# Two gated cross-attention layers, each followed by a routed expert layer

A Trainium2 kernel in raw Bass, and a series of changes to it. Each change is traced through the code, then its result is given.

The kernel keeps 32 token tiles in `x_all` and works on them in 8 groups of 4, through two gated cross-attention parts, each followed by a routed expert part. Every engine runs its own list of parts, and within a part `pipeline` calls `step(a, m, t)` so that up to three groups are in flight: one being prepared, one in its main work, one being finished. In the expert parts PE multiplies into PSUM banks `Z`, `SBC`, `Y` and `MISC`, ACT applies the nonlinearity and makes the high halves, and DVE scales the hidden values in two-slot buffers and makes the low halves. `product3` sums three products of high and low halves for precision. Ordering between engines, and between many instructions of one engine, comes from explicit semaphore counts, most of them computed from the group and chunk number, as by `at` and `before`.

## The inputs

The reference program's inputs, by name, type and shape:

~~~text
x: float32 [32, 128, 128]
ctx_1024: float32 [32, 77, 128]
mask_SxS2_bk1: bool [128, 77]
g_xattn: float32 [2]
g_ffn: float32 [2]
L0_xattn_w_q: float32 [128, 128]
L0_xattn_w_k: float32 [128, 128]
L0_xattn_w_v: float32 [128, 128]
L0_ffn_Wg: float32 [128, 8]
L0_ffn_W1: float32 [8, 128, 256]
L0_ffn_b1: float32 [8, 256]
L0_ffn_W2: float32 [8, 256, 128]
L0_ffn_b2: float32 [8, 128]
L1_xattn_wq: float32 [128, 128]
L1_xattn_bq: float32 [128]
L1_xattn_wk: float32 [128, 128]
L1_xattn_bk: float32 [128]
L1_xattn_wv: float32 [128, 128]
L1_xattn_bv: float32 [128]
L1_xattn_wo: float32 [128, 128]
L1_xattn_bo: float32 [128]
L1_ffn_W_gate_router: float32 [128, 8]
L1_ffn_expert_bias: float32 [8]
L1_ffn_Wg: float32 [8, 128, 96]
L1_ffn_Wu: float32 [8, 128, 96]
L1_ffn_Wd: float32 [8, 96, 128]
L1_ffn_Wg_s: float32 [128, 96]
L1_ffn_Wu_s: float32 [128, 96]
L1_ffn_Wd_s: float32 [96, 128]
~~~

## The kernel

This version passes the check below. Parts that the changes do not touch are left out, as marked.

~~~python
from contextlib import ExitStack
import concourse.bass as bass
from concourse import mybir
F32 = mybir.dt.float32
F32R = mybir.dt.float32r
BF16 = mybir.dt.bfloat16
F16 = mybir.dt.float16
U8 = mybir.dt.uint8
ALU = mybir.AluOpType
ACT = mybir.ActivationFunctionType
AX = mybir.AxisListType
P = 128
D = 128
NB = 32
TG = 4
NG = NB // TG
GT = TG * P
S2 = 77
SK = 78
GK = TG * SK
E = 8
HC = 2
F1 = 96
FC = 7
NH = 16
DH = 8
HQ = 4
NC4 = NH // HQ
LAG = 3
VW = 10
EPS = 1e-5
EPS_ROUTE = 1e-20
MASK_FILL = -998244352.0
TAKEN = -3.0e38
HALF_RANGE = 10.397207708399179
class Group:
    def __init__(self, i, c):
        self.i, self.c, self.parity = i, c, c % 2
    def at(self, n, k):
        return n * self.c + k if self.i is None else self.i * (2 * n) + (n * self.c + k)
    def pair(self, n, k):
        return n * (self.c // 2) + k if self.i is None else self.i * n + (n * (self.c // 2) + k)
    def tiles(self):
        return bass.ds(self.at(TG, 0), TG)
    def tile(self, t):
        return bass.ds(self.at(TG, t), 1)
    def cols(self, n):
        return bass.ds(self.at(n, 0), n)
# ... lines 49 to 57 left out
    def __init__(self, eng, sem, g, n):
        self.eng, self.sem, self.g, self.n, self.k = eng, sem, g, n, 0
# ... lines 60 to 67 left out
    def end(self):
        assert self.k == self.n, (self.k, self.n)
WIDTH = dict(wg0=P, b2=P, sel0=E * P, w1=E * HC * P, w2=E * HC * P, wq=NC4 * P, wg1=P, sel1=FC * P,
             wgu=2 * FC * P, wd=FC * P)
WCOL, NW = {}, 0
# ... lines 73 to 75 left out
WPIECE = NW // NG
assert WPIECE * NG == NW and WCOL["wg0"][1] <= WPIECE
def flamingo_kernel(nc, x, ctxT, mask, gates, ident_in, part_in, rank_in, weights, wq0, wk0, wv0T,
# ... lines 79 to 81 left out
    def sb(name, shape, dt=F32):
        return scope[0].enter_context(nc.sbuf_tensor(name, shape, dt))
    def new_scope():
        if scope[0] is not ctx:
            scope[0].close()
        scope[0] = ExitStack()
    def sem(name):
        return ctx.enter_context(nc.semaphore(name))
    with ctx:
        psum = ctx.enter_context(nc.psum_tensor("psum", [P, 8, 512], F32))
# ... lines 92 to 115 left out
        def wpart(name):
            c0, c1 = WCOL[name]
            return w_hi[:, c0:c1], w_lo[:, c0:c1]
# ... lines 119 to 181 left out
        class LayerNorm:
            def __init__(self, name, t_bank, bufs, to_split=True, dst=None):
# ... lines 184 to 187 left out
                self.t_ready = sem(f"{name}_transposed")
                self.hi_done = sem(f"{name}_high_done")
                self.lo_done = sem(f"{name}_low_done")
                self.chain = sem(f"{name}_dve_chain")
                self.pchain = sem(f"{name}_pool_chain")
            def dve_stats(self, v, g):
                st, m, _, _, _ = self.bufs
                p = g.parity
                link = Link(v, self.chain, g, 1)
                for t in range(TG):
                    ins = v.bn_stats(st[:, p, t, :], x_all[:, g.tile(t), :])
                link(ins, wait_apart)
                for t in range(TG):
                    ins = v.bn_aggr(m[:, p, t, :], st[:, p, t, :])
                ins.then_inc(self.stats_ready, 1)
# ... lines 203 to 209 left out
            def dve_norm(self, v, g):
                _, m, _, rs, xo = self.bufs
                p = g.parity
                v.wait_ge(self.rstd_ready, g.at(1, 1))
                for t in range(TG):
                    ins = v.tensor_scalar(xo[:, p, t, :], x_all[:, g.tile(t), :], m[:, p, t, 0:1],
                                          rs[:, p, t:t + 1], ALU.subtract, ALU.mult)
                ins.then_inc(self.xn_ready, 1)
            def pe_transpose(self, pe, g):
                xo = self.bufs[4]
                pe.wait_ge(self.xn_ready, g.at(1, 1))
                for t in range(TG):
                    ins = pe.transpose(self.bank[:, t * P:(t + 1) * P], xo[:, g.parity, t, :], ident[:])
                ins.then_inc(self.t_ready, 1)
            def act_high(self, a, g):
                a.wait_ge(self.t_ready, g.at(1, 1))
                if self.split:
                    o = xh[:, g.cols(1), :]
                    a.activation(o, self.bank.rearrange("p (a c) -> p a c", a=1), ACT.Copy).then_inc(self.hi_done, 1)
                else:
                    a.activation(self.dst[:, g.parity, :], self.bank, ACT.Copy).then_inc(self.hi_done, 1)
            def dve_low(self, v, g):
                v.wait_ge(self.hi_done, g.at(1, 1))
                v.tensor_tensor(xl[:, g.cols(1), :], self.bank.rearrange("p (a c) -> p a c", a=1),
                                xh[:, g.cols(1), :].bitcast(F32), ALU.subtract).then_inc(self.lo_done, 1)
        class RouterLogits:
            def __init__(self, name, ln, wh, wl, lt_bank, lg_bank):
                self.ln, self.wh, self.wl, self.lt_bank, self.lg_bank = ln, wh, wl, lt_bank, lg_bank
                self.lt_ready = sem(f"{name}_logits_t")
                self.lt_copied = sem(f"{name}_logits_t_copied")
                self.lg_ready = sem(f"{name}_logits_ready")
                self.lg_copied = sem(f"{name}_logits_copied")
            def pe_product(self, pe, g):
                pe.wait_ge(self.ln.lo_done, g.at(1, 1))
                h, l = xh[:, g.cols(1), :], xl[:, g.cols(1), :]
                o = self.lt_bank.rearrange("p (a c) -> p a c", a=1)
# ... lines 246 to 248 left out
            def act_copy(self, a, g):
                a.wait_ge(self.lt_ready, g.at(1, 1))
                a.activation(lt_s[:, g.parity, :], self.lt_bank, ACT.Copy).then_inc(self.lt_copied, 1)
            def pe_transpose(self, pe, g):
                pe.wait_ge(self.lt_copied, g.at(1, 1))
                for t in range(TG):
                    ins = pe.transpose(self.lg_bank[:, t * P:(t + 1) * P],
                                       lt_s[:, g.parity, t * P:(t + 1) * P], ident[:])
                ins.then_inc(self.lg_ready, 1)
            def dve_copy(self, v, g):
                v.wait_ge(self.lg_ready, g.at(1, 1))
                v.tensor_copy(logits[:, g.tiles(), :],
                              self.lg_bank.rearrange("p (t e) -> p t e", t=TG)[:, :, 0:E]).then_inc(self.lg_copied, 1)
        def product3(pe, o, wh, wl, h, l, start=True, stop=True):
            pe.matmul(o, wh, h, start=start, stop=False)
            pe.matmul(o, wh, l, start=False, stop=False)
            return pe.matmul(o, wl, h, start=False, stop=stop)
        def sp_setup(sp):
            xv = x.rearrange("b p d -> p b d")
            half = NB // 2
            sp.dma_start(x_all[:, 0:half, :], xv[:, 0:half, :]).then_inc(s_x[0], 16)
            for n, (dst, src) in enumerate(small):
                sp.dma_start(dst, src).then_inc(s_small, 16)
            sp.dma_start(x_all[:, half:NB, :], xv[:, half:NB, :]).then_inc(s_x[1], 16)
        sp_parts.append(sp_setup)
        def pool_setup(q):
            q.memset(half_neg[:], -0.5).then_inc(s_pool, 1)
            q.wait_ge(s_pool, 1)
# ... lines 277 to 279 left out
            def link(ins):
                k[0] += 1
                ins.then_inc(s_dvec, 1)
                v.wait_ge(s_dvec, k[0])
# ... lines 284 to 296 left out
        def act_setup(a):
            a.wait_ge(s_small, 16 * len(small))
            a.activation(tg[:], gate_in[:], ACT.Tanh).then_inc(s_tanh, 1)
            a.wait_ge(s_m0, 1)
            a.activation(w_m0[:], bank[0][:, 0:P], ACT.Copy).then_inc(s_m0e, 1)
        act_parts.append(act_setup)
        def pe_setup(pe):
            pe.wait_ge(s_small, 16 * len(small))
            pe.matmul(bank[0][:, 0:P], w_wk0[:], w_wq0[:], start=True, stop=True).then_inc(s_m0, 1)
            pe.wait_ge(s_dve_setup, 1)
            pe.wait_ge(s_m0e, 1)
        pe_parts.append(pe_setup)
        def pool_split(q, a):
            raw, cols = stage[:, a.parity, :], a.cols(WPIECE)
            wait_apart(q, s_dma[a.parity], a.pair(16, 16))
            q.tensor_copy(w_hi[:, cols], raw).then_inc(s_split_hi, 1)
            q.wait_ge(s_split_hi, a.at(1, 1))
            q.tensor_tensor(w_lo[:, cols], raw, w_hi[:, cols].bitcast(F32), ALU.subtract).then_inc(s_split, 1)
# ... lines 315 to 323 left out
        A = with_a
# ... lines 325 to 345 left out
        def pool_a(q):
            def step(a, m, t):
                if t:
                    ln1.pool_rstd(q, t)
                if a:
                    ln0.pool_rstd(q, a)
                    pool_split(q, a)
            pipeline(q, step)
        pool_parts.append(pool_a)
        def pe_a(pe):
            def step(a, m, t):
                if m:
                    p = m.parity
                    pe.wait_ge(ln0.hi_done, m.at(1, 1))
                    pe.wait_ge(a_k_done, m.at(1, 1))
                    if not (m.i is None and m.c == 0):
                        pe.wait_ge(a_sub, m.at(1, 0))
                    for b in range(TG):
# ... lines 364 to 366 left out
                if a:
                    p = a.parity
                    first = a.i is None and a.c == 0
                    pe.wait_ge(a_ctx[p], a.pair(16, 16))
                    if not first:
                        pe.wait_ge(a_k_done, a.at(1, 0))
                        pe.wait_ge(a_v_done, a.at(1, 0))
                        pe.wait_ge(ln0.hi_done, a.at(1, 0))
                    pe.matmul(bank[1][:, 0:GK], w_m0[:], ctxg[:, p, :], start=True, stop=True).then_inc(a_k_ready, 1)
                    for b in range(TG):
# ... lines 377 to 380 left out
                if m:
                    p = m.parity
                    pe.wait_ge(a_exp, m.at(1, 1))
                    if not (m.i is None and m.c == 0):
                        pe.wait_ge(a_pt_done, m.at(1, 0))
                    for b in range(TG):
# ... lines 387 to 390 left out
                if m:
                    p = m.parity
                    pe.wait_ge(a_pt_done, m.at(1, 1))
                    pe.wait_ge(a_v_done, m.at(1, 1))
                    if not (m.i is None and m.c == 0):
                        pe.wait_ge(a_res, m.at(1, 0))
                    for b in range(TG):
# ... lines 398 to 427 left out
        def dve_a(v):
# ... lines 429 to 431 left out
            def step(a, m, t):
                if t:
                    p = t.parity
                    v.wait_ge(a_o_ready, t.at(1, 1))
                    for b in range(TG):
                        ins = v.scalar_tensor_tensor(
                            out=x_all[:, t.tile(b), :], in0=bank[5][:, b * P:(b + 1) * P].rearrange("p (a c) -> p a c", a=1),
                            scalar=A["rg"][:, p, b:b + 1], in1=x_all[:, t.tile(b), :], op0=ALU.mult, op1=ALU.add)
# ... lines 440 to 454 left out
                if a:
                    if not (a.i is None and a.c < 2):
                        v.wait_ge(ln0.t_ready, a.at(1, -1))
                    ln0.dve_norm(v, a)
# ... lines 459 to 475 left out
            def link(ins):
                k[0] += 1
                ins.then_inc(s_rchain, 1)
                v.wait_ge(s_rchain, k[0])
            def bc(t):
                return t[:].unsqueeze(2).broadcast_to([P, NB, E])
            rankb = rank[:].unsqueeze(1).broadcast_to([P, NB, E])
            def pick(values, best, onehot):
                link(v.tensor_reduce(best[:], values, AX.X, ALU.max))
                link(v.tensor_tensor(rt["pick"][:], values, bc(best), ALU.is_ge))
                link(v.tensor_tensor(rt["tmp"][:], rt["pick"][:], rankb, ALU.mult))
                link(v.tensor_reduce(r1["c"][:], rt["tmp"][:], AX.X, ALU.max))
                link(v.tensor_tensor(onehot, rt["tmp"][:], bc(r1["c"]), ALU.is_equal))
# ... lines 489 to 525 left out
        def dve_route0(v):
            v.wait_ge(lg0.lg_copied, NG)
            links_used[0] = dve_route(v, 0, 0, 0, rt_b, r1)
        dve_parts.append(dve_route0)
        def act_route0(a):
            a.wait_ge(s_ract, 1)
            a.activation(r1["e"][:], r1["d"][:], ACT.Exp, bias=zero_col[:, 0:1]).then_inc(s_re, 1)
        act_parts.append(act_route0)
        B = dict(hr=sb("b_hr", [P, 2, HC, GT]), hs=sb("b_hs", [P, 2, HC, GT]),
                 hh=sb("b_hh", [P, 2, HC, GT], F32R), hl=sb("b_hl", [P, 2, HC, GT], F32R),
                 y=sb("b_y", [P, 2, GT]))
        class ExpertPass:
            def __init__(self, name, n, y):
# ... lines 539 to 546 left out
                self.scaled = sem(f"{name}_hidden_scaled")
                self.hi_done = sem(f"{name}_hidden_high")
                self.lo_done = sem(f"{name}_hidden_low")
                self.used = sem(f"{name}_hidden_used")
                self.y_done = sem(f"{name}_y_copied")
                self.yt_ready = sem(f"{name}_y_transposed")
                self.res = sem(f"{name}_residual_done")
            def first(self, g):
                return g.i is None and g.c == 0
            def before(self, eng, s, g, k, back):
                if g.i is None and self.n * g.c + k - back < 0:
                    return
                eng.wait_ge(s, g.at(self.n, k - back + 1))
            def prev(self, m, t, k, back=1):
                return (m, k - back) if k >= back else (t, self.n + k - back)
            def dve_place(self, v, a):
                p = a.parity
                if not (a.i is None and a.c < 2):
                    v.wait_ge(self.st_ready, a.at(1, -1))
                v.tensor_copy(ss[:, p, :, 0:E], sc_h[:, a.tiles(), :].bitcast(F32))
                v.tensor_copy(ss[:, p, :, 32:32 + E], sc_l[:, a.tiles(), :].bitcast(F32)).then_inc(self.ss_ready, 1)
            def pe_place(self, pe, a, misc):
                pe.wait_ge(self.ss_ready, a.at(1, 1))
                for b in range(TG):
                    ins = pe.transpose(misc[:, b * P:(b + 1) * P], ss[:, a.parity, b, :], ident[:])
                ins.then_inc(self.st_ready, 1)
            def act_place(self, a_, a, misc):
                a_.wait_ge(self.st_ready, a.at(1, 1))
                a_.activation(st[:, a.parity, :], misc, ACT.Copy).then_inc(self.st_done, 1)
            def act_high(self, a_, g, k):
                self.before(a_, self.scaled, g, k, 0)
                self.before(a_, self.used, g, k, 2)
                q = (self.n * g.c + k) % 2
                a_.activation(*self.high(q), ACT.Copy).then_inc(self.hi_done, 1)
            def dve_low(self, v, g, k):
                self.before(v, self.hi_done, g, k, 0)
                q = (self.n * g.c + k) % 2
                o, i0, i1 = self.low(q)
                v.tensor_tensor(o, i0, i1, ALU.subtract).then_inc(self.lo_done, 1)
            def act_y(self, a_, t, ybank):
                a_.wait_ge(self.used, t.at(self.n, self.n))
                a_.activation(self.y[:, t.parity, :], ybank, ACT.Copy).then_inc(self.y_done, 1)
            def pe_y(self, pe, t, misc):
                pe.wait_ge(self.y_done, t.at(1, 1))
                for b in range(TG):
                    ins = pe.transpose(misc[:, b * P:(b + 1) * P], self.y[:, t.parity, b * P:(b + 1) * P], ident[:])
                ins.then_inc(self.yt_ready, 1)
            def dve_residual(self, v, t, misc):
                v.wait_ge(self.yt_ready, t.at(1, 1))
                xt = x_all[:, t.tiles(), :]
                v.tensor_tensor(xt, misc.rearrange("p (b c) -> p b c", b=TG), xt, ALU.add).then_inc(self.res, 1)
                wait_apart(v, self.res, t.at(1, 1))
        Z, SBC, Y, MISC = [bank[0:2], bank[2:4]], [bank[4], bank[5]], bank[6], bank[7]
# ... lines 600 to 604 left out
        def w1s(w, e, c):
            return w[:, (e * HC + c) * P:(e * HC + c + 1) * P]
        def pe_b(pe):
            pe.wait_ge(s_split, NG)
            pe.wait_ge(ln1.lo_done, NG)
            def up(g, e):
                q = e % 2
# ... lines 612 to 621 left out
            def down(g, e):
                q = e % 2
                if e == 0:
                    if not xb.first(g):
                        pe.wait_ge(xb.y_done, g.at(1, 0))
                    pe.matmul(Y, b2h, st[:, g.parity, :], start=True, stop=False)
                    pe.matmul(Y, b2l, st[:, g.parity, :], start=False, stop=False)
                xb.before(pe, xb.lo_done, g, e, 0)
                for c in range(HC):
                    ins = product3(pe, Y, w1s(w2h, e, c), w1s(w2l, e, c), Bb["hh"][:, q, c, :], Bb["hl"][:, q, c, :],
                                   start=False, stop=(e == E - 1 and c == HC - 1))
                ins.then_inc(xb.used, 1)
            def place(a):
                xb.pe_place(pe, a, MISC)
            def y_back(a, t):
                if a:
                    pe.wait_ge(xb.st_done, a.at(1, 1))
                elif not xb.first(t):
                    pe.wait_ge(ln2.lo_done, t.at(1, 0))
                xb.pe_y(pe, t, MISC)
            def step(a, m, t):
                for e in range(E if m else LAG):
                    if m:
                        up(m, e)
                    g, k = xb.prev(m, t, e, LAG)
                    if g:
                        down(g, k)
                    if m and e == 1 and a:
                        place(a)
                    if m and e == 4 and t:
                        y_back(a, t)
                    if m and e == 7 and t:
                        ln2.pe_transpose(pe, t)
                if not m:
                    if a:
                        place(a)
                    if t:
                        y_back(a, t)
                        ln2.pe_transpose(pe, t)
            pipeline(pe, step)
        pe_parts.append(pe_b)
        def act_b(a_):
            def relu(g, e):
                q = e % 2
                xb.before(a_, xb.z_ready, g, e, 0)
                xb.before(a_, xb.scaled, g, e, 2)
                for c in range(HC):
                    ins = a_.activation(Bb["hr"][:, q, c, :], Z[q][c], ACT.Relu, bias=b1s[:, e, c:c + 1])
                ins.then_inc(xb.z_read, 1)
            def step(a, m, t):
                if m:
                    for e in range(E):
                        if e == LAG and t:
                            xb.act_y(a_, t, Y)
                        relu(m, e)
                        g, k = xb.prev(m, t, e)
                        if g:
                            xb.act_high(a_, g, k)
                        if e == 2 and a:
                            xb.act_place(a_, a, MISC)
                        if e == 7 and t:
                            ln2.act_high(a_, t)
                else:
                    if t:
                        xb.act_high(a_, t, E - 1)
                        xb.act_y(a_, t, Y)
                    if a:
                        xb.act_place(a_, a, MISC)
                    if t:
                        ln2.act_high(a_, t)
            pipeline(a_, step)
        act_parts.append(act_b)
        def dve_b(v):
            v.memset(ss[:], 0.0).then_inc(xb.ss_chain, 1)
            v.wait_ge(xb.ss_chain, 1)
            def scale(g, e):
                q = e % 2
                xb.before(v, xb.z_read, g, e, 0)
                xb.before(v, xb.bc_ready, g, e, 0)
                xb.before(v, xb.lo_done, g, e, 2)
                v.tensor_tensor(Bb["hs"][:, q, :, :], Bb["hr"][:, q, :, :],
                                SBC[q].unsqueeze(1).broadcast_to([P, HC, GT]), ALU.mult).then_inc(xb.scaled, 1)
            def low(g, k):
                xb.before(v, xb.used, g, k, 2)
                xb.dve_low(v, g, k)
            def step(a, m, t):
                if m:
                    for e in range(E):
                        scale(m, e)
                        g, k = xb.prev(m, t, e)
                        if g:
                            low(g, k)
                        if e == 0 and a:
                            xb.dve_place(v, a)
                        if e == 5 and t:
                            xb.dve_residual(v, t, MISC)
                            ln2.dve_stats(v, t)
                        if e == 6 and t:
                            ln2.dve_norm(v, t)
                        if e == 7 and t:
                            ln2.dve_low(v, t)
                else:
                    if a:
                        xb.dve_place(v, a)
                    if t:
                        low(t, E - 1)
                        xb.dve_residual(v, t, MISC)
                        ln2.dve_stats(v, t)
                        ln2.dve_norm(v, t)
                        ln2.dve_low(v, t)
            pipeline(v, step)
        dve_parts.append(dve_b)
        def pool_b(q):
            def step(a, m, t):
                if t:
                    ln2.pool_rstd(q, t)
            pipeline(q, step)
        pool_parts.append(pool_b)
        new_scope()
        NU = 9
        NQ = TG * NC4
        NHALF = NQ // 2
        w1_0, w1_1 = WCOL["w1"][0], WCOL["w2"][1]
        qs = w_hi[:, w1_0:w1_1].rearrange("p (a c t) -> p a c t", a=2, c=NC4)
        ks = w_lo[:, w1_0:w1_0 + 2 * NC4 * GK].rearrange("p (a c b k) -> p a c b k", a=2, c=NC4, b=TG)
        kb = sb("c_kb", [P, 2, NC4, HQ, SK], F32R)
        lowpart = sb("c_lowpart", [P, 2, GT], F32R)
        v3 = sb("c_v3", [S2, 2, TG, NH, 3, VW], BF16)
        vf = sb("c_vf", [S2, TG * D])
        vr = sb("c_vr", [S2, TG * D])
        vr2 = sb("c_vr2", [S2, TG * D])
        mx1 = sb("c_mx", [P, 2, 2 * HQ])
        sm1 = sb("c_sm", [P, 2, 2 * HQ, S2])
        pf1 = sb("c_pf", [P, 2, 2 * HQ, S2])
        ph = sb("c_ph", [S2, 2, HQ * P], F16)
        pl_ = sb("c_pl", [S2, 2, HQ * P], F16)
        o10 = sb("c_o10", [P, NH, VW])
        oi = sb("c_oi", [P, NH])
        on = sb("c_on", [P, 2, TG, D])
        ot = sb("c_ot", [P, 2, GT])
        c_ctx = [sem("c_ctx_loaded0"), sem("c_ctx_loaded1")]
        u_ready, u_act, u_read = sem("c_prep_ready"), sem("c_prep_low"), sem("c_prep_read")
        v_ready, v_split, v_chain = sem("c_values_ready"), sem("c_values_split"), sem("c_values_chain")
        kb_zero, kb_ready = sem("c_keys_cleared"), sem("c_keys_placed")
        s1_ready, s1_max, s1_sub, s1_exp = sem("c_scores"), sem("c_max"), sem("c_shifted"), sem("c_exp")
        t1_ready, hi_done, lo_done, pv_used = sem("c_probs_t"), sem("c_probs_high"), sem("c_probs_low"), sem("c_pv")
        o_read, o_inv, o_done = sem("c_out_summed"), sem("c_out_inverse"), sem("c_out_normed")
        ot_ready, ot_done = sem("c_out_transposed"), sem("c_out_t_copied")
        wo_ready, c_res = sem("c_projected"), sem("c_residual_done")
        M1 = bank[6]
        MU = [bank[5], bank[7]]
        ln3 = LayerNorm("c_ln", M1, (stats, mv, vpe, rstd, xn))
        lg1 = RouterLogits("c_router", ln3, wg1h, wg1l, M1, M1)
        def before(eng, s, n, g, k, back=0, wait=None):
            if g.i is None and n * g.c + k - back < 0:
                return
            if wait:
                wait(eng, s, g.at(n, k - back + 1))
            else:
                eng.wait_ge(s, g.at(n, k - back + 1))
        def lagged(m, t, k):
            return (m, k) if k >= 0 else (t, NQ + k)
# ... lines 784 to 791 left out
        def pe_c(pe):
# ... lines 793 to 797 left out
                    w = slice(u * P, (u + 1) * P)
                    ins = product3(pe, o.rearrange("p (a c) -> p a c", a=1), wqh[:, w], wql[:, w],
                                   xh[:, a.cols(1), :], xl[:, a.cols(1), :])
                elif u < 2 * NC4:
                    if u == NC4:
                        pe.wait_ge(c_ctx[p], a.pair(16, 16))
                    c = u - NC4
                    ins = pe.matmul(o[:, 0:GK], wk1[:, c * P:(c + 1) * P], ctxg[:, p, :], start=True, stop=True)
                else:
                    for b in range(TG):
                        ins = pe.matmul(o[0:S2, b * D:(b + 1) * D], ctxg[:, p, b * SK:b * SK + S2], wv1[:],
                                        start=True, stop=True)
                ins.then_inc(u_ready, 1)
            def scores(m, h):
                b = h // 2
                before(pe, s1_sub, NHALF, m, h, 1)
                if h == 0:
                    pe.wait_ge(u_read, m.at(NU, NU))
                if h % 2 == 0:
                    pe.wait_ge(kb_ready, m.at(TG, b + 1))
                for k in range(2):
                    c = (h % 2) * 2 + k
                    o = bank[k][:, 0:GK]
                    pe.matmul(o, ident_bf[:], mask_bf[:].unsqueeze(1).broadcast_to([P, HQ, SK]), start=True, stop=False)
                    ins = pe.matmul(o, qs[:, m.parity, c, b * P:(b + 1) * P],
                                    kb[:, b % 2, c, :, :].rearrange("p j k -> p (j k)"), start=False, stop=True)
                ins.then_inc(s1_ready, 1)
            def transpose(g, q):
                h = q // 2
                before(pe, s1_exp, NHALF, g, h)
                before(pe, lo_done, NQ, g, q, 2)
                for j in range(HQ):
                    ins = pe.transpose(bank[2 + q % 2][0:S2, j * P:(j + 1) * P],
                                       pf1[:, h % 2, (q % 2) * HQ + j, :], ident[:])
                ins.then_inc(t1_ready, 1)
            def values(g, q):
                b, c = q // NC4, q % NC4
                before(pe, lo_done, NQ, g, q)
                if c == 0:
                    before(pe, o_read, TG, g, b, 1)
                    if b == 0:
                        pe.wait_ge(v_split, g.at(1, 1))
                for j in range(HQ):
                    h = c * HQ + j
                    o = bank[4][:, h * 3 * VW:(h + 1) * 3 * VW]
                    vv = v3[:, g.parity, b, h, :, :].rearrange("p s d -> p (s d)")
                    pe.matmul(o, ph[:, q % 2, j * P:(j + 1) * P], vv, start=True, stop=False)
                    ins = pe.matmul(o, pl_[:, q % 2, j * P:(j + 1) * P], vv, start=False, stop=True)
                ins.then_inc(pv_used, 1)
            def turn_out(t):
                pe.wait_ge(o_done, t.at(TG, TG))
                for b in range(TG):
                    ins = pe.transpose(M1[:, b * P:(b + 1) * P], on[:, t.parity, b, :], ident[:])
                ins.then_inc(ot_ready, 1)
            def project(t):
                pe.wait_ge(ot_done, t.at(1, 1))
                for b in range(TG):
                    o = M1[:, b * P:(b + 1) * P]
                    pe.matmul(o, ones_row[:], bo1[:], start=True, stop=False)
                    ins = pe.matmul(o, ot[:, t.parity, b * P:(b + 1) * P], wo1[:], start=False, stop=True)
                ins.then_inc(wo_ready, 1)
            def step(a, m, t):
                for i in range(NQ):
                    if m and i % 2 == 0:
                        scores(m, i // 2)
                    g, q = lagged(m, t, i - 3)
                    if g:
                        transpose(g, q)
                    g, q = lagged(m, t, i - 5)
                    if g:
                        values(g, q)
                    if a and 0 <= i - 5 < NU:
                        prepare(a, i - 5)
                    if t and i == 7:
                        turn_out(t)
                    if t and i == 9:
                        project(t)
                    if t and i == 12:
                        ln3.pe_transpose(pe, t)
                    if t and i == 13:
                        lg1.pe_product(pe, t)
                    if t and i == 15:
                        lg1.pe_transpose(pe, t)
            pe.wait_ge(ln2.lo_done, NG)
            pipeline(pe, step)
        pe_parts.append(pe_c)
        def act_c(a_):
            def prepare(a, u):
                o = MU[(NU * a.c + u) % 2]
                k, c, w = (0, u, GT) if u < NC4 else (1, u - NC4, GK)
                before(a_, u_ready, NU, a, u)
                blo = (bqlo, bklo)[k]
                a_.activation(lowpart[:, (NU * a.c + u) % 2, 0:w], o[:, 0:w], ACT.Identity, bias=blo[:, c:c + 1],
                              scale=part[:, k:k + 1]).then_inc(u_act, 1)
            def high(g, q):
                before(a_, t1_ready, NQ, g, q)
                before(a_, pv_used, NQ, g, q, 2)
                a_.activation(ph[:, q % 2, :], bank[2 + q % 2][0:S2, :], ACT.Copy).then_inc(hi_done, 1)
            def exp(m, h):
                before(a_, s1_sub, NHALF, m, h)
                before(a_, t1_ready, NQ, m, 2 * h + 1, 4)
                a_.activation(pf1[:, h % 2, :, :], sm1[:, h % 2, :, :], ACT.Exp, bias=bias_hr[:, 0:1],
                              scale=exp_scale[:, 0:1]).then_inc(s1_exp, 1)
            def step(a, m, t):
                for i in range(NQ):
# ... lines 903 to 914 left out
                    if t and i == 14:
                        lg1.act_copy(a_, t)
            pipeline(a_, step)
        act_parts.append(act_c)
        def dve_c(v):
# ... lines 920 to 947 left out
            def low(g, q):
                before(v, hi_done, NQ, g, q)
                before(v, pv_used, NQ, g, q, 2)
                v.tensor_tensor(pl_[:, q % 2, :], bank[2 + q % 2][0:S2, :], ph[:, q % 2, :], ALU.subtract).then_inc(lo_done, 1)
            def combine(g, b):
                before(v, pv_used, NQ, g, NC4 * b + NC4 - 1)
# ... lines 954 to 960 left out
            def residual(t):
                v.wait_ge(wo_ready, t.at(1, 1))
                xt = x_all[:, t.tiles(), :].rearrange("p b d -> p (b d)")
                v.scalar_tensor_tensor(out=xt, in0=M1, scalar=tg[:, 1:2], in1=xt,
                                       op0=ALU.mult, op1=ALU.add).then_inc(c_res, 1)
                wait_apart(v, c_res, t.at(1, 1))
            def step(a, m, t):
                for i in range(NQ):
# ... lines 969 to 986 left out
                    if t and i == 15:
                        lg1.dve_copy(v, t)
            pipeline(v, step)
        dve_parts.append(dve_c)
        def pool_c(q_):
            q_.wait_ge(ln2.lo_done, NG)
            q_.memset(kb[:].bitcast(F32), 0.0).then_inc(kb_zero, 1)
            q_.memset(v3[:], 0.0).then_inc(kb_zero, 1)
# ... lines 995 to 1001 left out
                def heads(t):
                    return t[:].rearrange("p (b h d) -> p b h d", b=TG, h=NH)
                def split(s):
                    return v3[:, p, :, :, s, 0:DH]
# ... lines 1006 to 1034 left out
        B = dict(hr=sb("d_hr", [P, 2, HC, GT]), hs=sb("d_hs", [P, 2, 1, GT]),
# ... lines 1036 to 1042 left out
        def act_route1(a):
            a.wait_ge(lg1.lg_copied, NG)
            a.activation(rt["wt"][:], logits[:], ACT.Exp, bias=zero_col[:, 0:1], scale=-1.0).then_inc(s_re, 1)
        act_parts.append(act_route1)
        def dve_route1(v):
            dve_route(v, 1, links_used[0], 1, rt, r1)
        dve_parts.append(dve_route1)
        def gus(w, k, c):
            return w[:, (k * FC + c) * P:(k * FC + c + 1) * P]
        def pe_d(pe):
            pe.wait_ge(ln3.lo_done, NG)
            def up(g, e):
                q = (FC * g.c + e) % 2
# ... lines 1056 to 1062 left out
                    pe.wait_ge(xd.st_done, g.at(1, 1))
                xd.before(pe, xd.scaled, g, e, 2)
                pe.matmul(SBC[q], sel1[:, e, :], st[:, g.parity, :], start=True, stop=True).then_inc(xd.bc_ready, 1)
            def down(g, e):
                q = (FC * g.c + e) % 2
                if e == 0 and not xd.first(g):
                    pe.wait_ge(xd.y_done, g.at(1, 0))
                xd.before(pe, xd.lo_done, g, e, 0)
                product3(pe, Y, wdh[:, e * P:(e + 1) * P], wdl[:, e * P:(e + 1) * P], B["hh"][:, q, 0, :],
                         B["hl"][:, q, 0, :], start=(e == 0), stop=(e == FC - 1)).then_inc(xd.used, 1)
            def place(a):
                xd.pe_place(pe, a, MISC)
            def y_back(a, t):
                if a:
                    pe.wait_ge(xd.st_done, a.at(1, 1))
                elif not xd.first(t):
                    pe.wait_ge(xd.res, t.at(1, 0))
                xd.pe_y(pe, t, MISC)
            def step(a, m, t):
                for e in range(FC if m else LAG):
                    if m:
                        up(m, e)
                    g, k = xd.prev(m, t, e, LAG)
                    if g:
                        down(g, k)
                    if m and e == 1 and a:
                        place(a)
                    if m and e == 5 and t:
                        y_back(a, t)
                if not m:
                    if a:
                        place(a)
                    if t:
                        y_back(a, t)
            pipeline(pe, step)
        pe_parts.append(pe_d)
        def act_d(a_):
            def silu(g, e):
                q = (FC * g.c + e) % 2
                xd.before(a_, xd.z_ready, g, e, 0)
                xd.before(a_, d_mul, g, e, 2)
                a_.activation(sg[:, q, 0, :], Z[q][0], ACT.Silu).then_inc(d_silu, 1)
            def step(a, m, t):
                if m:
                    for e in range(FC):
                        if e == LAG and t:
                            xd.act_y(a_, t, Y)
                        silu(m, e)
                        g, k = xd.prev(m, t, e)
                        if g:
                            xd.act_high(a_, g, k)
                        if e == 2 and a:
                            xd.act_place(a_, a, MISC)
                else:
                    if t:
                        xd.act_high(a_, t, FC - 1)
                        xd.act_y(a_, t, Y)
                    if a:
                        xd.act_place(a_, a, MISC)
            pipeline(a_, step)
        act_parts.append(act_d)
        def dve_d(v):
            v.tensor_copy(sg_gate_h[:], tg[:, 3:4]).then_inc(xd.ss_chain, 1)
            v.wait_ge(xd.ss_chain, 1)
            v.tensor_tensor(sg_gate_l[:], tg[:, 3:4], sg_gate_h[:].bitcast(F32), ALU.subtract).then_inc(xd.ss_chain, 1)
            v.wait_ge(xd.ss_chain, 2)
            v.tensor_copy(ss[:, :, :, E:E + 1].rearrange("p a b c -> p (a b) c"),
                          sg_gate_h[:].bitcast(F32).unsqueeze(1).broadcast_to([P, 2 * TG, 1]))
            v.tensor_copy(ss[:, :, :, 32 + E:33 + E].rearrange("p a b c -> p (a b) c"),
                          sg_gate_l[:].bitcast(F32).unsqueeze(1).broadcast_to([P, 2 * TG, 1]))
            def mul(g, e):
                q = (FC * g.c + e) % 2
                xd.before(v, d_silu, g, e, 0)
                v.tensor_tensor(sg[:, q, 1, :], sg[:, q, 0, :], Z[q][1], ALU.mult).then_inc(d_mul, 1)
            def scale(g, e):
                q = (FC * g.c + e) % 2
                xd.before(v, d_mul, g, e, 0)
                xd.before(v, xd.bc_ready, g, e, 0)
                xd.before(v, xd.lo_done, g, e, 2)
                v.tensor_tensor(B["hs"][:, q, 0, :], sg[:, q, 1, :], SBC[q], ALU.mult).then_inc(xd.scaled, 1)
            def low(g, k):
                xd.before(v, xd.used, g, k, 2)
                xd.dve_low(v, g, k)
            def step(a, m, t):
                if m:
                    for e in range(FC):
                        mul(m, e)
                        g, k = xd.prev(m, t, e)
                        if g:
                            low(g, k)
                        scale(m, e)
                        if e == 0 and a:
                            xd.dve_place(v, a)
                        if e == 6 and t:
                            xd.dve_residual(v, t, MISC)
                else:
                    if a:
                        xd.dve_place(v, a)
                    if t:
                        low(t, FC - 1)
                        xd.dve_residual(v, t, MISC)
            pipeline(v, step)
        dve_parts.append(dve_d)
        def sp_d(sp):
            ov = out.rearrange("b p d -> p b d")
            with sp.Fori(0, NG // 2) as i:
                for c in range(2):
                    g = Group(i, c)
                    sp.wait_ge(xd.res, g.at(1, 1))
                    sp.dma_start(ov[:, g.tiles(), :], x_all[:, g.tiles(), :]).then_inc(s_out[c], 16)
            for c in range(2):
                sp.wait_ge(s_out[c], 16 * (NG // 2))
        sp_parts.append(sp_d)
        scope[0].close()
        @block.sync
        def _(sp):
            for f in sp_parts:
                f(sp)
        @block.gpsimd
        def _(q):
            for f in pool_parts:
                f(q)
        @block.scalar
        def _(a):
            for f in act_parts:
                f(a)
        @block.vector
        def _(v):
            for f in dve_parts:
                f(v)
        @block.tensor
        def _(pe):
            for f in pe_parts:
                f(pe)
_OUT_SHAPE = (NB, P, D)
def kernel(**inputs):
    import numpy as np
    import concourse.bacc as bacc
    from concourse.bass_utils import run_bass_kernel_spmd
    a = {k: np.asarray(v) for k, v in inputs.items()}
    z = lambda *shape: np.zeros(shape, np.float32)
    ctxT = z(D, NB, SK)
    ctxT[:, :, :S2] = a["ctx_1024"].transpose(2, 0, 1)
    gates = np.broadcast_to(np.concatenate([a["g_xattn"], a["g_ffn"]])[None, :], (P, 4))
    def stack(w):
        o = np.zeros(w.shape[:-1] + (NC4, HQ, 4, DH), np.float32)
        o[..., 0:3, :] = w.reshape(w.shape[:-1] + (NC4, HQ, 1, DH))
        return o.reshape(w.shape[:-1] + (NC4 * P,))
    def columns(v):
        return stack(v).reshape(NC4, P).T
    def side_by_side(w):
        n = -(-w.shape[0] // P)
        o = z(n * P, w.shape[1])
        o[:w.shape[0]] = w
        return o.reshape(n, P, w.shape[1]).transpose(1, 0, 2).reshape(P, -1)
    def router(w):
        o = z(D, P)
        o[:, :E] = w
        return o
    def hidden(experts, shared):
        o = z(D, FC * P)
        o[:, :E * F1] = experts.transpose(1, 0, 2).reshape(D, E * F1)
        o[:, E * F1:(E + 1) * F1] = shared
        return o
# ... lines 1227 to 1262 left out
    for name, v in arrays.items():
        v = np.ascontiguousarray(v)
        maps[f"in_{name}"] = v
        args[name] = nc.dram_tensor(f"in_{name}", v.shape, mybir.dt.from_np(v.dtype), kind="ExternalInput").ap()
    args["out"] = nc.dram_tensor("out_dram", _OUT_SHAPE, F32, kind="ExternalOutput").ap()
# ... lines 1268 to 1271 left out
~~~

## The check

Each version is built for the chip and then run in the instruction-level simulator with its race detector on. The run must end, and the outputs must be finite and agree with the reference within bounds. A version can fail by a data race (a PSUM bank conflict among them), a semaphore race, a deadlock, NaN or inf, wrong values, a read of memory that it has not written, or a refusal by the build. The simulator fills memory that was never written with NaN and refuses most reads of bytes that still belong to an earlier tile.

## Change 1, to the kernel above

~~~diff
--- before.py
+++ after.py
@@ -1138,7 +1138,7 @@
                 q = (FC * g.c + e) % 2
                 xd.before(v, d_mul, g, e, 0)
                 xd.before(v, xd.bc_ready, g, e, 0)
-                xd.before(v, xd.lo_done, g, e, 2)
+                xd.before(v, xd.hi_done, g, e, 2)
                 v.tensor_tensor(B["hs"][:, q, 0, :], sg[:, q, 1, :], SBC[q], ALU.mult).then_inc(xd.scaled, 1)
             def low(g, k):
                 xd.before(v, xd.used, g, k, 2)
@@ -1153,7 +1153,7 @@
                         scale(m, e)
                         if e == 0 and a:
                             xd.dve_place(v, a)
-                        if e == 6 and t:
+                        if e == 5 and t:
                             xd.dve_residual(v, t, MISC)
                 else:
                     if a:
~~~

In `dve_d`, `scale` now waits on `xd.hi_done` instead of `xd.lo_done` two chunks back, and `xd.dve_residual` moves from `e == 6` to `e == 5`. Two things are to be checked: whether `xd.dve_low` has finished reading a `B["hs"]` slot before `scale` rewrites it, and whether `pe_d` can raise `xd.yt_ready` without any DVE work queued behind `xd.dve_residual`.

Each pass of the loop in `dve_d` queues `mul(m, e)`, then `low` for chunk e−1, then `scale(m, e)`. The slot that `scale(m, e)` rewrites belonged to chunk e−2, whose `low` was queued one pass earlier, ahead of `mul(m, e)`. `scale` still executes `xd.before(v, d_mul, g, e, 0)`, and `mul(m, e)` raises `d_mul`. The Trainium skill's PSUM page states that VectorE's queue is strict FIFO and that attached increments fire on completion, so this count covers the read by `xd.dve_low`.

By the residual at `e == 5`, `mul(m, 5)` has waited for `d_silu` of chunk 5, `low` for `xd.used` of chunk 2 and `scale(m, 5)` for `xd.bc_ready` of chunk 5. PE is therefore past `up(m, 5)` and `down(m, 2)`, and `y_back` is next.

`y_back` waits for `xd.st_done` and `xd.y_done`. ACT queues `xd.act_place` at `e == 2` and `xd.act_y` at `e == LAG`, both ahead of `silu(m, 5)`. Without `a` it asks for `xd.res` of the preceding group, raised a step earlier. Nothing behind the residual is needed.

Verdict: it passes the check.

Result: the version passed the check.

## Change 2, to the kernel above

~~~diff
--- before.py
+++ after.py
@@ -713,10 +713,10 @@
                             low(g, k)
                         if e == 0 and a:
                             xb.dve_place(v, a)
-                        if e == 5 and t:
+                        if e == 4 and t:
                             xb.dve_residual(v, t, MISC)
                             ln2.dve_stats(v, t)
-                        if e == 6 and t:
+                        if e == 5 and t:
                             ln2.dve_norm(v, t)
                         if e == 7 and t:
                             ln2.dve_low(v, t)
@@ -846,6 +846,8 @@
                 ins.then_inc(pv_used, 1)
             def turn_out(t):
                 pe.wait_ge(o_done, t.at(TG, TG))
+                if not (t.i is None and t.c == 0):
+                    pe.wait_ge(lg1.lg_copied, t.at(1, 0))
                 for b in range(TG):
                     ins = pe.transpose(M1[:, b * P:(b + 1) * P], on[:, t.parity, b, :], ident[:])
                 ins.then_inc(ot_ready, 1)
~~~

In `dve_b`, `xb.dve_residual` with `ln2.dve_stats` and `ln2.dve_norm` each run one expert earlier, and `turn_out` gains a wait on `lg1.lg_copied`. Two things are to be checked: whether `y_back` can raise `xb.yt_ready` without DVE work queued behind `xb.dve_residual`, and whether the `lg1.lg_copied` count awaited is reached without anything that follows `turn_out` on PE.

On DVE the residual at `e == 4` follows `scale(m, 4)`, which waited for `xb.bc_ready` and `xb.z_read` of chunk 4. The second count comes from `relu(m, 4)`, which ACT queues behind `xb.act_place` (`e == 2`) and `xb.act_y` (`e == LAG`, 3). ACT is strict FIFO in the Trainium skill, so `xb.st_done` and `xb.y_done` have reached what `y_back` asks. PE's `down(m, 1)` ahead of it waits for `xb.lo_done` of chunk 1, raised by the `low` at `e == 2`. Without `a`, `ln2.lo_done` of the preceding group comes from the previous step. Every DVE count needed stands ahead of the residual, and `ln2.dve_norm` at `e == 5` still follows `ln2.dve_stats`.

`t.at(1, 0)` is the number of groups before `t`, and `lg1.dve_copy` adds one to `lg1.lg_copied` per group. The last one needed is the closing call, `i == 15`, of DVE's preceding step. It waits for `lg_ready` from `lg1.pe_transpose` at PE's `i == 15` of that same step, fed by `lg1.act_copy` at `i == 14` and `lg1.pe_product` at `i == 13`. Both PE calls precede `turn_out(t)`, which comes at `i == 7` of the next step, so the wait is met.

Verdict: it passes the check.

Result: the version passed the check.

## Change 3, on top of change 1

~~~diff
--- before.py
+++ after.py
@@ -698,7 +698,7 @@
                 q = e % 2
                 xb.before(v, xb.z_read, g, e, 0)
                 xb.before(v, xb.bc_ready, g, e, 0)
-                xb.before(v, xb.lo_done, g, e, 2)
+                xb.before(v, xb.hi_done, g, e, 2)
                 v.tensor_tensor(Bb["hs"][:, q, :, :], Bb["hr"][:, q, :, :],
                                 SBC[q].unsqueeze(1).broadcast_to([P, HC, GT]), ALU.mult).then_inc(xb.scaled, 1)
             def low(g, k):
@@ -1111,6 +1111,8 @@
                         g, k = xd.prev(m, t, e)
                         if g:
                             xd.act_high(a_, g, k)
+                        if e == 1 and t:
+                            xd.act_y(a_, t, Y)
                         if e == 2 and a:
                             xd.act_place(a_, a, MISC)
                 else:
~~~

In `dve_b`, `scale` now waits on `xb.hi_done` instead of `xb.lo_done`, and `act_d` gains a call of `xd.act_y` at `e == 1` beside the one at `e == LAG`. Two things are to be checked: whether `xb.dve_low` has finished reading a `Bb["hs"]` slot before `scale` rewrites it, and whether `xd.y_done` lets `down` write `Y` only after every `xd.act_y` read.

A pass of `dve_b` queues `scale(m, e)` and then `low` for the chunk before. `low` of chunk 0, at `e == 1`, subtracts out of slot 0 of `Bb["hs"]` and raises `xb.lo_done`. `scale(m, 2)` follows directly and writes slot 0 again. Its three waits are `xb.z_read` of chunk 2, raised by a `relu` that asked DVE for `xb.scaled` of chunk 0; `xb.bc_ready` of chunk 2; and `xb.hi_done` of chunk 0, which `low` itself had to await. PE consumes `xb.lo_done` of chunk 0 only in `down` at `e == 3`, behind `up(m, 2)`. None of the three shows the read finished. The Trainium skill's VectorE page says the drain between operations is not a fence, so the write to `Bb["hs"]` races.

In `act_d` each step with both `m` and `t` now makes two `xd.act_y` copies and two increments of `xd.y_done`. `down` awaits `g.at(1, 0)`, reached after one copy per earlier group, so `Y` can be overwritten under the second copy. That is a second fault, met later: `pe_d` opens with `pe.wait_ge(ln3.lo_done, NG)`, after the expert part of `dve_b`.

Verdict: it fails with a data race.

Result: the version failed with a data race.

~~~text
RaceCondition: Single-core race (core 0)
WRITE(b_hs) without proper synchronization with prior op READ(b_hs) which is DVE instruction #338, but this WRITE is only synchronized with DVE instructions through #336.
Prior Instruction I-2201 : DVE TensorTensor wait:S[b_hidden_high]>=1 out=[dt.float32r@b_hl_set:[[2048, 128], [1, 1024]]] in=[dt.float32@b_hs_set:[[2048, 128], [1, 1024]], dt.float32@b_hh_set:[[2048, 128], [1, 1024]]] op=AluOpType.subtract  update:S[b_hidden_low]++1
Current Instruction I-2205 : DVE TensorTensor wait:S[b_hidden_high]>=1 out=[dt.float32@b_hs_set:[[2048, 128], [1, 1024]]] in=[dt.float32@b_hr_set:[[2048, 128], [1, 1024]], dt.float32@psum_set+2048:[[4096, 128], [0, 2], [1, 512]]] op=AluOpType.mult  update:S[b_hidden_scaled]++1
~~~
